# A change to a kernel

A Trainium2 kernel in raw Bass for eight cores. Each change is traced through the code before it is run; then its result is given, and at the end why.

## The inputs

From the reference program:

~~~python
kernel_name = 'mk_adaln_d1_jaxref_1024_7e81a6'
def setup_inputs(seed: int = 0):
    np.random.seed(seed)
    _w = jnp.asarray
    def _L0_attn_setup():
        import jax, jax.numpy as jnp
        import numpy as np
        K_HEADS = 16
        key = jax.random.key(seed)
        k1, k2 = jax.random.split(key)
        z = jax.random.normal(k1, (2, 2048, 1024), dtype=jnp.float32)
        W_qkv = jax.random.normal(k2, (3072, 1024), dtype=jnp.float32) * (1.0 / np.sqrt(1024))
        return {'z': z, 'W_qkv': W_qkv}
    _L0_attn_in = _L0_attn_setup()
    def _L0_ffn_setup():
        import jax, jax.numpy as jnp
        import numpy as np
        HIDDEN = 1024
        INNER = 4096
        def _weight_quant(w):
            scale = 1.0 / jnp.clip(jnp.mean(jnp.abs(w)), 1e-05)
            wq = jnp.clip(jnp.round(w * scale), -1.0, 1.0) / scale
            return w + jax.lax.stop_gradient(wq - w)
        def _act_quant(x):
            scale = 127.0 / jnp.clip(jnp.max(jnp.abs(x), axis=-1, keepdims=True), 1e-05)
            xq = jnp.clip(jnp.round(x * scale), -128.0, 127.0) / scale
            return x + jax.lax.stop_gradient(xq - x)
        def _bitlinear(x, w):
            return jnp.einsum('bsi,oi->bso', _act_quant(x), _weight_quant(w))
        key = jax.random.key(seed)
        k0, k1, k2, k3 = jax.random.split(key, 4)
        x = jax.random.normal(k0, (4, 2048, HIDDEN), dtype=jnp.float32)
        w_gate = jax.random.normal(k1, (INNER, HIDDEN), dtype=jnp.float32) / np.sqrt(HIDDEN)
        w_up = jax.random.normal(k2, (INNER, HIDDEN), dtype=jnp.float32) / np.sqrt(HIDDEN)
        w_down = jax.random.normal(k3, (HIDDEN, INNER), dtype=jnp.float32) / np.sqrt(INNER)
        return {'x': x, 'w_gate': w_gate, 'w_up': w_up, 'w_down': w_down}
    _L0_ffn_in = _L0_ffn_setup()
    _L0_c = _w((lambda *s: np.random.randn(*s).astype(np.float32) * 0.05)(8, 1024))
    _L0_wmod = _w((lambda *s: np.random.randn(*s).astype(np.float32) * 0.05)(1024, 6 * 1024) * (1024 ** -0.5))
    _d = {
        "L0_attn_z": _L0_attn_in["z"],
        "L0_attn_W_qkv": _L0_attn_in["W_qkv"],
        "L0_ffn_w_gate": _L0_ffn_in["w_gate"],
        "L0_ffn_w_up": _L0_ffn_in["w_up"],
        "L0_ffn_w_down": _L0_ffn_in["w_down"],
        "L0_c": _L0_c,
        "L0_wmod": _L0_wmod,
    }
    _x0 = _d["L0_attn_z"]
    _d["L0_attn_z"] = jax.random.normal(jax.random.fold_in(jax.random.key(seed), 1), (8, 2048, 1024), dtype=_x0.dtype)
    del _x0
    return _d
~~~

## The kernel

This version passes the check below. Parts that the changes do not touch are left out, as marked.

~~~python
import numpy as np
import concourse.bass as bass
import concourse.mybir as mybir
from collections import defaultdict, deque, namedtuple
from concourse.bass_utils import run_bass_kernel_spmd
F32 = mybir.dt.float32
BF16 = mybir.dt.bfloat16
I32 = mybir.dt.int32
FP8 = mybir.dt.float8e4
AF = mybir.ActivationFunctionType
ALU = mybir.AluOpType
AX = mybir.AxisListType.X
D, T, NH, DH, NI = 1024, 2048, 16, 64, 4096
NP = NH // 2
NDB = D // 128
RND = 1.5 * 2.0 ** 23
EPS = 1e-5
ROOT = float(127 << 22)
INV_ROOT = float(0x5f3759df)
TOP = 320.0
BANK_GAP = 4
NPT = 8
LAST = 32 * 16
NV = 4
NSTG = 5
VP = 72
ON_POOL = (1, 2, 3)
ON_ACT = (range(8), range(8), range(8), (1, 3, 4, 5, 7))
AV_FIRST, AV_STEP = 4.0, 0.9
Job = namedtuple("Job", "kind a b c n cost bank use")
class Plan:
    def __init__(self):
        self.slots = []
        self.jobs = []
        self.jid = {}
        self.proj = defaultdict(list)
        self.av = defaultdict(list)
        self.div = defaultdict(list)
        self.add = defaultdict(list)
        self.x2 = defaultdict(list)
        self.ln = defaultdict(list)
        self.qn = defaultdict(list)
        self.loads = defaultdict(list)
        self.parts = defaultdict(list)
        self.use = {}
# ... lines 46 to 51 left out
    def bank(self, b):
        self.uses[b] += 1
        return b, self.uses[b]
    def job(self, kind, a, b, c, n, cost, bank):
        j = len(self.jobs)
        self.jobs.append(Job(kind, a, b, c, n, cost, *self.bank(bank)))
        self.jid[(kind, a, b, c)] = j
        if kind == "qk":
            self.sqi[(a, b, c)] = len(self.sqi)
        return j
    def make(self):
        order = [("qk", 0, 1, 0), ("v", 0, 0, 0), ("v", 0, 1, 0),
                 ("qk", 0, 1, 1), ("nm", 0, 1, 0), ("v", 0, 2, 0), ("v", 0, 3, 0),
                 ("qk", 0, 1, 2), ("nm", 0, 1, 1), ("v", 0, 4, 0), ("v", 0, 5, 0),
                 ("qk", 0, 1, 3), ("nm", 0, 1, 2), ("v", 0, 6, 0), ("nm", 0, 1, 3),
                 ("qk", 0, 0, 0), ("v", 0, 7, 0), ("nm", 0, 0, 0)]
        size = {"qk": (8, 1.0), "nm": (1, 1.0), "v": (16, 0.5), "sc": (1, 0.5)}
        ends = [0.0] * 4
        for j, o in enumerate(order):
            self.job(*o, *size[o[0]], j % 4)
            ends[j % 4] = 1e-3 * j
            self.proj[("P", (0, 0, 0, 1, 1, 1, 1, 2, 2, 2, 2, 3, 3, 3, 3, 3, 3, 3)[j])].append(
                (j, 0, self.jobs[j].n))
        ended = len(order)
        queue, st = deque(), {"cur": None, "at": 0, "due": 0.0, "ended": ended, "one": False,
                              "now": 0}
        scaled, meaned = set(), set()
        def put(kind, a, b, c, first=False):
            n, cost = size[kind]
            (queue.appendleft if first else queue.append)((kind, a, b, c, n, cost))
            st["due"] += n * cost
        def run(slot, budget):
            used = 0.0
            while used < budget:
                if st["cur"] is None:
                    if not queue:
                        return
                    if budget < 1e6 and st["now"] - min(ends[:2]) < BANK_GAP:
                        return
                    b = 1 if st["one"] or ends[1] < ends[0] else 0
                    st["cur"], st["at"] = self.job(*queue.popleft(), b), 0
                j = st["cur"]
                J = self.jobs[j]
                i0 = st["at"]
                while st["at"] < J.n and used < budget:
                    st["at"] += 1
                    used += J.cost
                    st["due"] -= J.cost
                self.proj[slot].append((j, i0, st["at"]))
                if st["at"] == J.n:
                    ends[J.bank] = st["now"] if budget < 1e6 else st["now"] + 1e-3 * st["ended"]
                    st["ended"] += 1
                    st["cur"] = None
                    if J.kind == "sc":
                        scaled.add(J.a)
        bg = deque()
        for m in range(2):
            bg.extend(("mean", m, k) for k in range(32))
        bg.append(("sum", 0, 0))
        bg.extend(("mod", 0, k) for k in range(24, 48))
        bg.append(("sum", 1, 0))
# ... lines 113 to 135 left out
        def tick(slot, step, start):
            quiet = step not in quiet_at
            for _ in range(len(later)):
                when, what, last = later.popleft()
                if when <= step and quiet and part(slot, *what):
                    bgs["under"] -= last
                else:
                    later.append((when, what, last))
            if start:
                bgs["credit"] += 1
                bgs["ahead"] = start
            if bgs["credit"] and bg and bgs["under"] < NSTG and not held[bgs["n"] % NSTG]:
                bgs["credit"] -= 1
                bgs["under"] += 1
                kind, m, k = bg.popleft()
                if kind in ("mean", "tern"):
                    b = bgs["n"] % NSTG
                    bgs["n"] += 1
                    held[b] = True
                    self.stg_uses[b] += 1
                    self.piece[(kind, m, k)] = (b, self.stg_uses[b])
                if kind != "sum":
                    self.loads[slot].append((kind, m, k))
                ps = {"mean": ["mean"], "tern": ["p1", "p2"], "mod": ["mod"],
                      "sum": ["sum", "scale"] if m != 1 else ["sum", "vb", "scale"]}[kind]
                for i, p in enumerate(ps):
                    later.append((step + bgs["ahead"] + 3 * i, (p, m, k), i == len(ps) - 1))
        def queue_group(c, q):
            if c + 1 == NP:
                todo = [(c, 0, n) for n in ((1, 2), (3,), (), ())[q]]
            elif q < 3:
                todo = [(c, 0, q + 1), (c + 1, 1, q)]
            else:
                todo = [(c + 1, 1, 3), (c + 1, 0, 0)]
            norm = None
            for t in todo:
                put("qk", *t)
                if norm:
                    put("nm", *norm)
                norm = t
            if c // 2 + 1 < NP // 2:
                put("v", c // 2 + 1, c % 2 * 4 + q, 0)
            if norm:
                put("nm", *norm)
        side, qside, ready, x2 = deque(), deque(), set(), set()
        def ln_stage(slot):
            g, name = side.popleft()
            if name in ("turn0", "turn1", "spread"):
                self.use[(name, g)] = self.bank(0)
            if name == "spread":
                ready.add(g)
            if name:
                self.ln[slot].append((g, name))
        def qn_stage(slot):
            g, name = qside.popleft()
            if name in ("maxT", "spread"):
                self.use[("q" + name, g)] = self.bank(1)
            if name:
                self.qn[slot].append((g, name))
        def norm2(g):
            w = []
            if g == 0:
                a = ([["load"]] + [w] * 9 +
                     [["stat0"], ["stat1"], ["root"], ["unit0", "mul0"], w, w, w, ["add0"], w,
                      ["unit1", "mul1"], w, w, ["max0"], ["size0", "add1"], w, ["round0"], w, w,
                      ["max1"], ["size1"], ["turn0"], ["alpha"], ["round1"], w, w, ["turn1"], w,
                      ["spread"]])
            else:
                a = ([["load"], w, w, ["stat0"], ["stat1"], ["root"], ["unit0"], ["mul0"], ["add0"],
                      ["unit1"], ["mul1"], ["max0"], ["size0", "add1"], w, ["round0"], ["max1"],
                      ["size1", "turn0"], ["alpha"], ["round1"], w, ["turn1"], w, ["spread"]])
            side.extend((g, names) for names in a)
        def ln_stages(slot):
            g, names = side.popleft()
            for name in names:
                side.appendleft((g, name))
                ln_stage(slot)
        def quant(g):
            qside.extend((g, n) for n in
                         ["comb", "", "maxT", "", "spread"] + ["q%d" % i for i in range(16)])
        avs = deque(range(LAST))
        step, began = 0, False
        while avs:
            s, slot = step, ("s", step)
            self.slots.append(slot)
            kt = s % 16
            if s < LAST:
                st["now"] = s
                if kt == 0:
                    run(("g", s), 1e9)
                    queue_group(s // 64, s // 16 % 4)
            while avs and avs[0] // 16 * 16 + AV_FIRST + AV_STEP * (avs[0] % 16) <= s and avs[0] <= s - 2:
                a = avs.popleft()
                self.av[slot].append(a)
                if a % 16 == 15:
                    g = a // 16
# ... lines 232 to 235 left out
                    self.add[at].append(g)
                    at = ("s", s + 5) if g < 31 else ("end",)
                    self.x2[at].append(("store", g))
                    if g + 2 < 32:
                        self.x2[("s", s + 8)].append(("load", g + 2))
            if s < LAST:
                run(slot, st["due"] / max(1, 13 - kt))
            if s >= 29 * 16 and 28 in x2 and not queue and st["cur"] is None:
                if not began:
                    began = True
                    st["one"] = True
                    norm2(0)
                if side:
                    ln_stages(slot)
# ... lines 250 to 260 left out
        def hook_a(slot, rate):
            for _ in range(rate):
                if side:
                    ln_stages(slot)
            if qside:
                qn_stage(slot)
            if bg or later:
                hooks[0] += 3
                bgs["credit"] += 1
                tick(slot, step + hooks[0], 4 if bg else None)
                run(slot, 1e9)
        norm2(1)
        for i in range(16):
            hook_a(("A", 0, i), 2)
        while side:
            ln_stages(("pre", 1))
        quant(0)
# ... lines 278 to 304 left out
    def __init__(self, eng):
        self.eng = eng
        self.seen = {}
    def wait_ge(self, sem, count):
        if self.seen.get(sem.name, 0) < count:
            self.eng.wait_ge(sem, count)
            self.seen[sem.name] = count
def build_nc():
    nc = bass.Bass("TRN2", target_bir_lowering=False)
    plan = Plan()
    def din(name, shape, dt=F32):
        return nc.dram_tensor(name, shape, dt, kind="ExternalInput").ap()
# ... lines 317 to 329 left out
    x2_d = nc.dram_tensor("x2d", [T, D], F32, kind="Internal").ap()
    row_d = nc.dram_tensor("rowd", [4, D], F32, kind="Internal").ap()
    td_d = nc.dram_tensor("td", [128, 32768], FP8, kind="Internal").ap()
    out_d = nc.dram_tensor("out", [T, D], F32, kind="ExternalOutput").ap()
    base = -(-nc.sbuf_base // 32) * 32
    KB = 1024
    def at(name, kb, shape, dt):
        return nc.alloc_sbuf_tensor_at(name, shape, dt, offset=base + int(kb * KB))[:]
# ... lines 338 to 379 left out
    PT = [at("PT%d" % i, o + 2 * i, [128, 1024], BF16) for i in range(NPT)]
# ... lines 381 to 415 left out
    psS = nc.alloc_psum_tensor("psS", [128, 2048], F32)[:]
    psV = nc.alloc_psum_tensor("psV", [128, 1024], F32)[:]
    psA, psD = psV[:, 0:512], psV[:, 512:1024]
    psO = psV.rearrange("p (h x) -> p h x", h=2)[:, :, 0:260].rearrange("p h (t e) -> p h t e", e=65)
    psP = nc.alloc_psum_tensor("psP", [128, 1024], F32)[:]
    psT = psP[:, 0:512].bitcast(BF16)
    def bankS(i):
        return psS[:, i * 512:(i + 1) * 512]
    def bankP(i):
        if i > 1:
            return (psA, psD)[i - 2]
        return psP[:, i * 512:(i + 1) * 512]
    def bc4(ap2):
        return ap2.unsqueeze(1).broadcast_to([128, 4, ap2.shape[1]])
    def bc3(ap2, rep):
        return ap2.unsqueeze(1).broadcast_to([128, rep, ap2.shape[1]])
    def half(hd):
        return slice(64 * hd, 64 * hd + 64)
# ... lines 434 to 450 left out
    pe_turn, pe_proj, pe_score, pe_av = sem("pe_turn"), sem("pe_proj"), sem("pe_score"), sem("pe_av")
# ... lines 452 to 455 left out
    act_sq, act_exp = sem("act_sq"), sem("act_exp")
# ... lines 457 to 465 left out
        sem("v_ty"), sem("v_gup"), sem("v_mab"), sem("v_comb"), sem("v_dg2"), sem("v_vq"), sem("v_ot"))
    own_g = sem("own_g")
    fills, x_normp, q_done, p1_done, xo_done = (
        sem("fills"), sem("x_normp"), sem("q_done"), sem("p1_done"), sem("xo_done"))
    aff, siz = sem("aff"), sem("siz")
    stg_free = [sem("stg_free%d" % i) for i in range(NSTG)]
    jobs, jid = plan.jobs, plan.jid
    def k_ready(c, n):
        J = jobs[jid[("qk", c, 1, n)]]
        return out[J.bank], J.use
    def v_ready(c, u):
        J = jobs[jid[("v", c // 2, u, 0)]]
        return out[J.bank], J.use
    def wm_slot(k):
        return k if k < 16 else k % 6
    def wm_count(k):
        return 16 * sum(wm_slot(i) == wm_slot(k) for i in range(k + 1))
    def wm_before(k):
        return max([i + 1 for i in range(k) if wm_slot(i) == wm_slot(k)], default=0)
    steps = plan.slots
    def tensor_program():
        pe, te = View(nc.tensor), nc.tensor
        def turn(n):
# ... lines 489 to 492 left out
            for db in range(8):
                b = db % 4
                if 8 * n + db >= 4:
                    p = 8 * n + db - 4
                    if p // 8 < 3 or p % 8 in ON_ACT[3]:
                        pe.wait_ge(act_turn, min(p, 24) + sum(i < p % 8 for i in ON_ACT[3]) * (p >= 24) + 1)
                    else:
                        pe.wait_ge(turn_v, sum(i not in ON_ACT[3] for i in range(p % 8)) + 1)
                for i in range(4):
                    t = n * 4 + i
# ... lines 503 to 505 left out
        def take(b, use):
            if use > 1:
                pe.wait_ge(out[b], use - 1)
        def proj(j, i0, i1):
            J = jobs[j]
# ... lines 511 to 545 left out
        def scores(s):
            g, kt = s // 16, s % 16
            c, q = g // 4, g % 4
            b = s % 2
            if s >= 2:
                pe.wait_ge(act_exp, s - 1)
            pe.wait_ge(*k_ready(c, kt // 4))
            pe.wait_ge(q_done, 4 * c + q + 1)
            for hd in range(2):
                ins = te.matmul(bankS(2 * b + hd), Kz[c % 2][hd][:, kt * 128:(kt + 1) * 128],
                                Qz[g % 3][hd], start=True, stop=True)
            ins.then_inc(pe_score, 1)
# ... lines 558 to 575 left out
        def norm2(g, stage):
            if stage[:4] == "turn":
                t = int(stage[4])
                take(*plan.use[(stage, g)])
                pe.wait_ge(ln_rnd, 2 * g + t + 1)
                for k in range(8):
                    ins = te.transpose(psT[:, k * 128:(k + 1) * 128],
                                       hb[:, k * 128:(k + 1) * 128], identb)
                ins.then_inc(pe_lnT, 1)
            elif stage == "spread":
                take(*plan.use[("spread", g)])
                pe.wait_ge(dg_done, g + 1)
                for k in range(2):
                    ins = te.matmul(bankP(0)[:, k * 128:(k + 1) * 128], onesf,
                                    dg1[:, k * 128:(k + 1) * 128], start=True, stop=True)
                ins.then_inc(pe_lnS, 1)
# ... lines 592 to 606 left out
        def between(slot):
            for g, stage in plan.ln[slot]:
                norm2(g, stage)
            for g, stage in plan.qn[slot]:
                quant(g, stage)
            for piece in plan.proj[slot]:
                proj(*piece)
# ... lines 614 to 686 left out
        for slot in steps:
# ... lines 688 to 713 left out
    def scalar_program():
        act, se = View(nc.scalar), nc.scalar
        def spread_out(x):
            var4 = bass.AP(bnm.tensor, 1, [[8, 128], [2, 4]])
            act.wait_ge(x_var, x + 1)
            se.activation(rstd[:, 12 * x:12 * x + 4], var4, AF.Sqrt,
                          bias=cst[:, 0:1]).then_inc(x_sd, 1)
        def turned(n):
            for db in ON_ACT[n]:
                act.wait_ge(pe_turn, 8 * n + db + 1)
                act.wait_ge(avec_done, 1)
                se.activation(hA[:, db * T + n * 512:db * T + (n + 1) * 512], bankS(db % 4),
                              AF.Identity, scale=avec[:, db:db + 1],
                              bias=modv[:, db:db + 1]).then_inc(act_turn, 1)
        def squares(j):
            J = jobs[j]
            if J.kind == "qk":
                sq = plan.sqi[(J.a, J.b, J.c)]
                act.wait_ge(pe_proj, j + 1)
                if sq >= 2:
                    before = [k for k, i in plan.sqi.items() if i == sq - 2][0]
                    act.wait_ge(pe_proj, jid[("nm",) + before] + 1)
                se.activation(sqn[sq % 2], bankP(J.bank), AF.Square).then_inc(act_sq, 1)
        def squared(slot):
            for j, i0, i1 in plan.proj[slot]:
                if i1 == jobs[j].n:
                    squares(j)
        def norm2(g, stage):
            if stage[:4] == "turn" and g:
                t = int(stage[4])
                act.wait_ge(pe_lnT, 2 * g + t + 1)
                if g >= 2:
                    act.wait_ge(pe_up, 16 * (g - 2) + 16)
                se.activation(hq[g % 2].rearrange("p (c t) -> p c t", c=8)[:, :, t * 128:(t + 1) * 128],
                              psT.rearrange("p (c t) -> p c t", c=8), AF.Copy).then_inc(out[0], 1)
        def quant(g, stage):
            if stage[0] == "q":
                i = int(stage[1:])
                act.wait_ge(v_vq, 16 * g + i + 1)
                se.activation(vq[i % 2], vq[i % 2], AF.Identity, bias=cst[:, 1:2]).then_inc(act_off, 1)
                act.wait_ge(act_off, 16 * g + i + 1)
                se.activation(gq[g % 2][:, i * 1024:i * 1024 + 512], vq[i % 2], AF.Identity,
                              bias=cst[:, 2:3]).then_inc(act_gq, 1)
        def between(slot):
# ... lines 758 to 761 left out
            for kind, m, k in plan.parts[slot]:
                if kind == "p2" and (slot[0] != "s" or slot[1] >= LAST):
                    b, use = plan.piece[("tern", m, k)]
                    if m == 2 and k >= 2:
                        act.wait_ge(d_td[k % 2], 16 * (k // 2))
                    act.wait_ge(p1_done, plan.p1i[(m, k)] + 1)
                    dst = tdo[k % 2] if m == 2 else (tg, tu)[m][:, k * 1024:(k + 1) * 1024]
                    se.activation(dst, stg[b], AF.Identity, bias=cst[:, 2:3],
                                  saturate=False).then_inc(stg_free[b], 1)
        def gate_up(g):
            def size_of(i):
                act.wait_ge(v_gup, 16 * g + i + 1)
                se.activation(sg[i % 3], gup[g % 2][:, i * 512:(i + 1) * 512],
                              AF.Abs).then_inc(act_abs, 1)
            for i in range(16):
                act.wait_ge(v_ty, 16 * g + i + 1)
                se.activation(sg[i % 3], sg[i % 3], AF.Silu).then_inc(act_silu, 1)
                if i:
                    size_of(i - 1)
                between(("A", g, i))
            size_of(15)
        se.dma_start(out=cst, in_=cst_d).then_inc(d_const, 16)
        se.dma_start(out=ident, in_=identf_d).then_inc(d_const, 16)
        act.wait_ge(d_const, 32)
        act.wait_ge(d_c, 16)
        se.activation(cB, cB, AF.Silu).then_inc(silu_c, 1)
        spread_out(0)
        act.wait_ge(x_stat, 1)
        for i in range(4):
            se.activation(xin[i], xin[i], AF.Identity, scale=rstd[:, 4 + i:5 + i],
# ... lines 792 to 803 left out
        for slot in steps:
# ... lines 805 to 828 left out
    def vector_program():
        dve, ve = View(nc.vector), nc.vector
        own = [0]
        def then(ins):
            ins.then_inc(own_v, 1)
            own[0] += 1
        def wait_own():
            dve.wait_ge(own_v, own[0])
        def mod_dot(k):
            dve.wait_ge(d_wm[wm_slot(k)], wm_count(k))
            dve.wait_ge(silu_c, 1)
            dve.wait_ge(mod_done, k)
            ve.scalar_tensor_tensor(mjunk, wm[wm_slot(k)], 1.0, cB, ALU.mult, ALU.mult,
                                    accum_out=modv[:, k:k + 1]).then_inc(mod_done, 1)
# ... lines 843 to 874 left out
        def root_newton(y, v, t):
            then(ve.tensor_scalar(y.bitcast(I32), v.bitcast(I32), -0.5, INV_ROOT,
                                  ALU.mult, ALU.add))
            for _ in range(3):
                wait_own()
                then(ve.tensor_mul(t, y, y))
                wait_own()
                then(ve.scalar_tensor_tensor(t, t, -0.5, v, ALU.mult, ALU.mult))
                wait_own()
                then(ve.scalar_tensor_tensor(y, t, 1.5, y, ALU.add, ALU.mult))
        def take_out(j):
            J = jobs[j]
# ... lines 887 to 897 left out
                    dve.wait_ge(pe_score, behind + 1)
                dve.wait_ge(fills, 8)
                ve.tensor_copy(dst[0], bank[half(0), :])
                ve.tensor_copy(dst[1], bank[half(1), :]).then_inc(out[J.bank], 1)
            elif J.kind == "nm":
                c, w, n = J.a, J.b, J.c
                dve.wait_ge(pe_proj, j + 1)
                dve.wait_ge(q_done, sum(jobs[i].kind == "nm" and not jobs[i].b for i in range(j)))
                if w:
                    ve.reduce_max(nkm[:, n:n + 1], bank, axis=AX).then_inc(out[J.bank], 1)
                    if n == 3:
                        dve.wait_ge(out[J.bank], J.use)
                        then(ve.reduce_max(nkm[:, 4:5], nkm[:, 0:4], axis=AX))
# ... lines 911 to 915 left out
                                         ALU.mult).then_inc(km_done, 1)
                else:
                    ve.tensor_scalar(yrt.bitcast(I32), bank.bitcast(I32), 0.5, ROOT,
                                     ALU.mult, ALU.add).then_inc(out[J.bank], 1)
            elif J.kind == "v":
                p, u = J.a, J.b
                dve.wait_ge(pe_proj, j + 1)
                dve.wait_ge(fills, 8)
                for i in range(2):
                    c = 2 * p + i
                    if c >= NV:
                        dve.wait_ge(pe_av, (c - NV) * 64 + 64)
                    dst = Vt[c % NV][:, u * 4 * VP:(u + 1) * 4 * VP].rearrange(
                        "p (k h e) -> p k h e", k=2, h=2)[:, :, :, 0:64]
                    src = bank.rearrange("p (k j h e) -> p k j h e", k=2, j=2, h=2)[:, :, i, :, :]
                    ins = ve.tensor_copy(dst, src)
                ins.then_inc(out[J.bank], 1)
            else:
                ms = mstat[:, 4 * J.a:4 * J.a + 4]
                dve.wait_ge(pe_proj, j + 1)
                ve.tensor_scalar(ms[:, 0:1], bank[:, 0:1], 1.0 / (NI * D), 1e-5, ALU.mult,
                                 ALU.max).then_inc(out[J.bank], 1)
                dve.wait_ge(out[J.bank], J.use)
                ve.reciprocal(ms[:, 1:2], ms[:, 0:1]).then_inc(scale_done, 1)
        def taken_out(slot):
            for j, i0, i1 in plan.proj[slot]:
                if i1 == jobs[j].n:
                    take_out(j)
        def divide(g):
            dve.wait_ge(pe_av, 16 * g + 16)
            rd = Dc.rearrange("p (h t) -> p h t", h=2)
            then(ve.reciprocal(rd, psO[:, :, :, 64]))
            wait_own()
            dve.wait_ge(x2_done, g)
            ve.tensor_tensor(Rt.rearrange("p (t h e) -> p h t e", t=4, h=2), psO[:, :, :, 0:64],
                             rd.unsqueeze(3).broadcast_to([128, 2, 4, 64]),
                             ALU.mult).then_inc(div_done, 1)
        def norm2(g, stage):
            t = int(stage[-1]) if stage[-1].isdigit() else 0
            x = x2n[:, t * 1024:(t + 1) * 1024]
            bank = bankP(0)
            if stage[:4] == "stat":
                dve.wait_ge(d_x2n, 16 * (g + 1))
                ve.bn_stats(lnb[:, 12 * t:12 * t + 6], x[:, 0:512])
                then(ve.bn_stats(lnb[:, 12 * t + 6:12 * t + 12], x[:, 512:1024]))
                wait_own()
                then(ve.bn_aggr(lnm[:, 2 * t:2 * t + 2], lnb[:, 12 * t:12 * t + 12]))
            elif stage == "root":
                mean, var = (lnm.rearrange("p (t e) -> p t e", e=2)[:, :, i] for i in range(2))
                wait_own()
                dve.wait_ge(aff, 2 * g)
                then(ve.tensor_scalar(lnr[:, 4:6], var, EPS, None, ALU.add))
                wait_own()
                root_newton(lnr[:, 0:2], lnr[:, 4:6], lnr[:, 6:8])
                wait_own()
                ve.scalar_tensor_tensor(lnr[:, 2:4], mean, -1.0, lnr[:, 0:2], ALU.mult,
                                        ALU.mult).then_inc(ln_r, 1)
            elif stage[:3] == "max":
                m, f = m1[:, 2 * g + t:2 * g + t + 1], sc1[:, t:t + 1]
                dve.wait_ge(aff, 2 * g + t + 1)
                dve.wait_ge(siz, 2 * (g - 1) + t + 1 if g else 0)
                then(ve.reduce_max(m, x, axis=AX, apply_absolute_value=True))
                wait_own()
                then(ve.tensor_scalar(m, m, EPS, None, ALU.max))
                wait_own()
                then(ve.reciprocal(f, m))
                wait_own()
                ve.tensor_scalar(f, f, 127.0, None, ALU.mult).then_inc(ln_max, 1)
            elif stage[:5] == "round":
                dve.wait_ge(siz, 2 * g + t + 1)
                dve.wait_ge(pe_lnT, 2 * g + t)
                ve.tensor_scalar(hb, x, RND, None, ALU.subtract).then_inc(ln_rnd, 1)
            elif stage[:4] == "turn" and g == 0:
                dve.wait_ge(pe_lnT, t + 1)
                ve.tensor_copy(hq[0].rearrange("p (c t) -> p c t", c=8)[:, :, t * 128:(t + 1) * 128],
                               psT.rearrange("p (c t) -> p c t", c=8)).then_inc(out[0], 1)
            elif stage == "alpha":
                dve.wait_ge(ln_max, 2 * g + 2)
                dve.wait_ge(scale_done, 1)
                then(ve.tensor_scalar(sc1[:, 2:4], m1[:, 2 * g:2 * g + 2], mstat[:, 0:1], 1.0 / 127.0,
                                      ALU.mult, ALU.mult))
                wait_own()
                dve.wait_ge(pe_lnS, g)
                for k in range(2):
                    ins = ve.tensor_scalar(dg1[:, k * 128:(k + 1) * 128], ident, sc1[:, 2 + k:3 + k],
                                           None, ALU.mult)
                ins.then_inc(dg_done, 1)
            elif stage == "spread":
                dve.wait_ge(pe_lnS, g + 1)
                ve.tensor_copy(alB[g % 2], bank[:, 0:256]).then_inc(out[0], 1)
# ... lines 1006 to 1075 left out
        def between(slot):
            for g, stage in plan.ln[slot]:
                norm2(g, stage)
            for g, stage in plan.qn[slot]:
                quant(g, stage)
            background(slot)
            taken_out(slot)
# ... lines 1083 to 1087 left out
            def product(i):
                dve.wait_ge(act_silu, 16 * g + i + 1)
                dve.wait_ge(pe_up, 16 * g + i + 1)
                if i == 0 and g >= 2:
                    dve.wait_ge(pe_down, 16 * (g - 2) + 16)
                ve.tensor_tensor(gb[:, i * 512:(i + 1) * 512], sg[i % 3], bankS(2 + i % 2),
                                 ALU.mult).then_inc(v_gup, 1)
            def maximum(i):
                dve.wait_ge(act_abs, 16 * g + i + 1)
                if i == 0:
                    ve.tensor_copy(mab, sg[i % 3]).then_inc(v_mab, 1)
                else:
                    dve.wait_ge(v_mab, 16 * g + i)
                    ve.tensor_max(mab, mab, sg[i % 3]).then_inc(v_mab, 1)
# ... lines 1102 to 1137 left out
        dve.wait_ge(mod_done, 16)
        ve.tensor_scalar(avec, modv[:, 8:16], 1.0, None, ALU.add).then_inc(avec_done, 1)
        stats(1)
        stats(2)
# ... lines 1142 to 1144 left out
        for db in range(8):
            if db not in ON_ACT[3]:
                dve.wait_ge(pe_turn, 24 + db + 1)
                dve.wait_ge(avec_done, 1)
                ve.tensor_scalar(hA[:, db * T + 1536:db * T + 2048], bankS(db % 4),
                                 avec[:, db:db + 1], modv[:, db:db + 1], ALU.mult,
                                 ALU.add).then_inc(turn_v, 1)
        taken_out(("P", 2))
        taken_out(("P", 3))
# ... lines 1154 to 1158 left out
        for slot in steps:
# ... lines 1160 to 1182 left out
        down(7)
    def gpsimd_program():
        pool, ge = View(nc.gpsimd), nc.gpsimd
        rows = {"tern": 0, "own": 0, "q": 0, "x2": 0}
        def load_wqk(c):
            if c >= 2:
                pool.wait_ge(pe_proj, jid[("qk", c - 2, 0, 3)] + 1)
            ge.dma_start(out=wqk[c % 2], in_=wqk_d[c * 128:(c + 1) * 128, :]).then_inc(d_wqk[c % 2], 16)
        def load_wv(p):
            if p:
                pool.wait_ge(pe_proj, jid[("v", p - 1, 7, 0)] + 1)
            ge.dma_start(out=wv, in_=wv_d[p * 128:(p + 1) * 128, :]).then_inc(d_wv, 16)
        def shift_rows(slot):
            for j, i0, i1 in plan.proj[slot]:
                J = jobs[j]
                if J.kind == "nm" and not J.b and i1 == J.n:
                    c, n = J.a, J.c
                    col = nkm[:, 6 + c % 2:7 + c % 2]
                    qz = Qz[(4 * c + n) % 3]
                    pool.wait_ge(out[J.bank], J.use)
                    pool.wait_ge(km_done, c + 1)
                    pool.wait_ge(p1_done, rows["tern"])
                    pool.wait_ge(x2_done, rows["x2"])
                    pool.wait_ge(q_done, rows["q"])
                    ge.tensor_scalar(qz[0][64:65, :], yrt[64:65, :], col[64:65, :], TOP,
                                     ALU.mult, ALU.add).then_inc(own_g, 1)
                    rows["own"] += 1
                    pool.wait_ge(own_g, rows["own"])
                    ge.tensor_scalar(qz[1][0:1, :], yrt[0:1, :], col[0:1, :], TOP,
                                     ALU.mult, ALU.add).then_inc(q_done, 1)
                    rows["q"] += 1
        def add_residual(g):
# ... lines 1215 to 1223 left out
            pool.wait_ge(d_xr[b], 16 * (g // 2 + 1))
            ge.tensor_tensor(xr[b], xr[b], Rt, ALU.add).then_inc(x2_done, 1)
            rows["x2"] += 1
        def norm2(g, stage):
            t = int(stage[-1]) if stage[-1].isdigit() else 0
            x = x2n[:, t * 1024:(t + 1) * 1024]
            if stage[:4] == "unit":
                pool.wait_ge(ln_r, g + 1)
                pool.wait_ge(q_done, rows["q"])
                ge.tensor_scalar(x, x, lnr[:, t:t + 1], lnr[:, 2 + t:3 + t], ALU.mult,
                                 ALU.add).then_inc(own_g, 1)
                rows["own"] += 1
            elif stage[:3] == "mul":
                pool.wait_ge(own_g, rows["own"])
                pool.wait_ge(d_rowl[1], 16)
                ge.tensor_tensor(x, x, bB, ALU.mult).then_inc(own_g, 1)
                rows["own"] += 1
                mul_at[t] = rows["own"]
            elif stage[:3] == "add":
                pool.wait_ge(own_g, mul_at[t])
                pool.wait_ge(d_rowl[2], 16)
                ge.tensor_tensor(x, x, sB, ALU.add).then_inc(aff, 1)
            elif stage[:4] == "size":
                pool.wait_ge(ln_max, 2 * g + t + 1)
                ge.tensor_scalar(x, x, sc1[:, t:t + 1], RND, ALU.mult, ALU.add).then_inc(siz, 1)
        mul_at = {}
        def background(slot):
# ... lines 1251 to 1263 left out
        def between(slot):
            for g, stage in plan.ln[slot]:
                norm2(g, stage)
            background(slot)
            shift_rows(slot)
        def add_out(n):
            pool.wait_ge(v_ot, n + 1)
            pool.wait_ge(d_xo[n % 3], 16 * (n // 3 + 1))
            ge.tensor_tensor(xo[n % 3], xo[n % 3], ot[n % 2], ALU.add).then_inc(xo_done, 1)
# ... lines 1273 to 1287 left out
        for n in range(1, 4):
# ... lines 1289 to 1291 left out
            for i in range(4):
                xs = xin[n * 4 + i]
                ge.tensor_scalar(xs, xs, rstd[:, 12 * n + 4 + i:12 * n + 5 + i],
                                 rstd[:, 12 * n + 8 + i:12 * n + 9 + i], ALU.mult,
                                 ALU.add).then_inc(x_normp, 1)
        shift_rows(("P", 3))
        for slot in steps:
# ... lines 1299 to 1333 left out
    def sync_program():
        sp, sy = View(nc.sync), nc.sync
        def x_load(t):
            sy.dma_start(out=xin[t], in_=x_d[t * 128:(t + 1) * 128, :]).then_inc(d_x[t], 16)
        def mod_load(k):
            b = wm_slot(k)
            sp.wait_ge(mod_done, wm_before(k))
            sy.dma_start(out=wm[b], in_=wmod_d[k * 128:(k + 1) * 128, :]).then_inc(d_wm[b], 16)
        def block(dram, c, q):
            return bass.AP(dram.tensor, q * 512 * D + c * 128, [[D, 128], [128 * D, 4], [1, 128]])
        def store_row(k):
            sp.wait_ge(*((gav_done, 1), (vb_done, 1), (mod_done, 32), (gbv_done, 1))[k])
            src = (gav, bvec, modv[:, 24:32], gbv)[k]
            sy.dma_start(out=bass.AP(row_d.tensor, k * D, [[8, 128], [1, 8]]),
                         in_=src).then_inc(d_row[k], 16)
        def load_row(k):
            sp.wait_ge(d_row[k], 16)
            if k:
                sp.wait_ge(pe_proj, jid[("qk", 7, 0, 3)] + 1)
            sy.dma_start(out=rowB[k], in_=bass.AP(row_d.tensor, k * D, [[0, 128], [1, D]])).then_inc(
                d_rowl[k], 16)
        def load_xr(g):
            b = g % 2
            c, q = g // 4, g % 4
            sp.wait_ge(d_x2[b], 16 * (g // 2))
            sy.dma_start(out=xr[b].rearrange("p (t e) -> p t e", t=4),
                         in_=block(x_d, c, q)).then_inc(d_xr[b], 16)
        def store_x2(g):
            b = g % 2
            c, q = g // 4, g % 4
            sp.wait_ge(x2_done, g + 1)
            sy.dma_start(out=block(x2_d, c, q),
                         in_=xr[b].rearrange("p (t e) -> p t e", t=4)).then_inc(d_x2[b], 16)
        def residual(slot):
            for what, g in plan.x2[slot]:
                {"store": store_x2, "load": load_xr, "row": store_row, "rowload": load_row}[what](g)
        def norm2(g, stage):
            if stage == "load":
                last = 28 + g // 2
                sp.wait_ge(pe_proj, jid[("qk", 7, 0, 3)] + 1)
                if g == 0:
                    load_row(1)
                sp.wait_ge(d_x2[last % 2], 16 * (last // 2 + 1))
                if g:
                    sp.wait_ge(ln_rnd, 2 * g)
                src = bass.AP(x2_d.tensor, g * 256 * D, [[D, 128], [128 * D, 2], [1, D]])
                sy.dma_start(out=x2n.rearrange("p (t e) -> p t e", t=2), in_=src).then_inc(d_x2n, 16)
                if g == 0:
                    load_row(2)
                    load_row(3)
        def background(slot):
            for kind, m, k in plan.parts[slot]:
                if kind == "p2" and m == 2:
                    b, use = plan.piece[("tern", m, k)]
                    sp.wait_ge(stg_free[b], use)
                    sy.dma_start(out=td_d[:, k * 1024:(k + 1) * 1024],
                                 in_=tdo[k % 2]).then_inc(d_td[k % 2], 16)
            for kind, m, k in plan.loads[slot]:
                if kind == "mod":
                    mod_load(k)
                else:
                    b, use = plan.piece[(kind, m, k)]
                    sp.wait_ge(pe_turn, 32)
                    if b == 4:
                        sp.wait_ge(mod_done, 16)
                    if use > 1:
                        sp.wait_ge(stg_free[b], use - 1)
                    src = (wg_d, wu_d, wd_d)[m]
                    sy.dma_start(out=stg[b], in_=src[:, k * 1024:(k + 1) * 1024]).then_inc(d_stg[b], 16)
        def between(slot):
            for g, stage in plan.ln[slot]:
                norm2(g, stage)
            background(slot)
        def down_loads(n):
            g, dp = n // 4, n % 4
            for k in range(2):
                d = 2 * n + k
                b = d % 4
                if d >= 4:
                    sp.wait_ge(pe_down, 2 * (d - 3))
                if n == 0:
                    for i in range(NSTG):
                        sp.wait_ge(stg_free[i], plan.stg_uses[i])
                if g == 0:
                    for i in range(2):
                        sp.wait_ge(d_td[i], 16 * (2 * d + 2))
                d8 = 2 * dp + k
                sy.dma_start(out=dt8[b], in_=td_d[:, d8 * 4096:(d8 + 1) * 4096]).then_inc(d_dt[b], 16)
            b = n % 3
            sp.wait_ge(d_out[b], 16 * (n // 3))
            sy.dma_start(out=xo[b], in_=out_block(x2_d, n)).then_inc(d_xo[b], 16)
        def out_block(dram, n):
            g, dh, tt = n // 4, n // 2 % 2, n % 2
            return dram[g * 256 + tt * 128:g * 256 + (tt + 1) * 128, dh * 512:(dh + 1) * 512]
        def store(n):
            sp.wait_ge(xo_done, n + 1)
            sy.dma_start(out=out_block(out_d, n), in_=xo[n % 3]).then_inc(d_out[n % 3], 16)
        def down(g):
            for dp in range(4):
                n = 4 * g + dp
                if n + 1 < 32:
                    down_loads(n + 1)
                if n:
                    store(n - 1)
                for i in range(4 if g < 7 else 0):
                    between(("C", g, 4 * dp + i))
# ... lines 1440 to 1457 left out
        for slot in steps:
# ... lines 1459 to 1487 left out
def kernel(L0_attn_z, L0_attn_W_qkv, L0_ffn_w_gate, L0_ffn_w_up, L0_ffn_w_down,
# ... lines 1489 to 1492 left out
    B = z.shape[0]
    ac = np.ascontiguousarray
    W = np.asarray(L0_attn_W_qkv, f32).reshape(NP, 2, 3, DH, NDB, 128)
    W = W.transpose(2, 0, 5, 4, 1, 3).reshape(3, NP, 128, NDB, 128)
    wqk = ac(np.stack([W[0], W[1]], axis=2).reshape(NP * 128, 2048))
    wv = ac(W[2].reshape(4, 2, 128, NDB, 128).transpose(0, 2, 3, 1, 4).reshape(4 * 128, 2048))
    def ffn_in(w):
        return ac(np.asarray(w, f32).reshape(32, 128, NDB, 128).transpose(3, 0, 2, 1)
                  .reshape(128, 32768))
# ... lines 1502 to 1509 left out
    shared = {
# ... lines 1511 to 1514 left out
        "cst": np.tile(np.array([[EPS, RND, -RND, 0.0]], f32), (128, 1)),
# ... lines 1516 to 1529 left out
~~~

## The check

Each version is built for the chip and then run in the instruction-level simulator with its race detector on. The run must end, and the outputs must be finite and agree with the reference within bounds. A version can fail by a data race, a semaphore race, a deadlock, NaN or inf, wrong values, a read of memory that it has not written, or a refusal by the build. The simulator fills memory that was never written with NaN and refuses most reads of bytes that still belong to an earlier tile.

## Change 1, to the kernel above

~~~diff
--- before.py
+++ after.py
@@ -19,6 +19,7 @@
 INV_ROOT = float(0x5f3759df)
 TOP = 320.0
 BANK_GAP = 4
+SUM_GAP = 3
 NPT = 8
 LAST = 32 * 16
 NV = 4
@@ -33,6 +34,7 @@
         self.slots = []
         self.jobs = []
         self.jid = {}
+        self.nth = {}
         self.proj = defaultdict(list)
         self.av = defaultdict(list)
         self.div = defaultdict(list)
@@ -59,6 +61,8 @@
         if kind == "qk":
             self.sqi[(a, b, c)] = len(self.sqi)
         return j
+    def finished(self, j):
+        self.nth[j] = len(self.nth) + 1
     def make(self):
         order = [("qk", 0, 1, 0), ("v", 0, 0, 0), ("v", 0, 1, 0),
                  ("qk", 0, 1, 1), ("nm", 0, 1, 0), ("v", 0, 2, 0), ("v", 0, 3, 0),
@@ -66,44 +70,68 @@
                  ("qk", 0, 1, 3), ("nm", 0, 1, 2), ("v", 0, 6, 0), ("nm", 0, 1, 3),
                  ("qk", 0, 0, 0), ("v", 0, 7, 0), ("nm", 0, 0, 0)]
         size = {"qk": (8, 1.0), "nm": (1, 1.0), "v": (16, 0.5), "sc": (1, 0.5)}
-        ends = [0.0] * 4
         for j, o in enumerate(order):
             self.job(*o, *size[o[0]], j % 4)
-            ends[j % 4] = 1e-3 * j
             self.proj[("P", (0, 0, 0, 1, 1, 1, 1, 2, 2, 2, 2, 3, 3, 3, 3, 3, 3, 3)[j])].append(
                 (j, 0, self.jobs[j].n))
-        ended = len(order)
-        queue, st = deque(), {"cur": None, "at": 0, "due": 0.0, "ended": ended, "one": False,
-                              "now": 0}
-        scaled, meaned = set(), set()
+            self.finished(j)
+        queue, sums = deque(), deque()
+        st = {"cur": None, "at": 0, "due": 0.0, "one": False, "now": 0}
+        free_at = [0.0, 0.0]
+        scaled = set()
         def put(kind, a, b, c, first=False):
             n, cost = size[kind]
             (queue.appendleft if first else queue.append)((kind, a, b, c, n, cost))
             st["due"] += n * cost
-        def run(slot, budget):
+            if kind == "qk":
+                st["due"] += 1.0
+        def free_bank(force):
+            busy = None if st["cur"] is None else self.jobs[st["cur"]].bank
+            open_ = [b for b in ((1,) if st["one"] else (0, 1))
+                     if b != busy and (force or free_at[b] <= st["now"])]
+            return min(open_, key=lambda b: free_at[b]) if open_ else None
+        def ended(J):
+            free_at[J.bank] = st["now"] + (BANK_GAP if J.kind == "qk" else 2)
+            if J.kind == "qk":
+                sums.append((st["now"] + SUM_GAP, (J.a, J.b, J.c)))
+            if J.kind == "sc":
+                scaled.add(J.a)
+        def one(slot, force):
+            if sums and (force or sums[0][0] <= st["now"]):
+                b = free_bank(force)
+                if b is not None:
+                    j = self.job("nm", *sums.popleft()[1], 1, 1.0, b)
+                    self.proj[slot].append((j, 0, 1))
+                    ended(self.jobs[j])
+                    self.finished(j)
+                    st["due"] -= 1.0
+                    return 1.0
+            if st["cur"] is None:
+                b = free_bank(force) if queue else None
+                if b is None:
+                    return 0.0
+                st["cur"], st["at"] = self.job(*queue.popleft(), b), 0
+            j = st["cur"]
+            J = self.jobs[j]
+            i = st["at"]
+            st["at"] += 1
+            st["due"] -= J.cost
+            if self.proj[slot] and self.proj[slot][-1][0] == j:
+                self.proj[slot][-1] = (j, self.proj[slot][-1][1], i + 1)
+            else:
+                self.proj[slot].append((j, i, i + 1))
+            if st["at"] == J.n:
+                st["cur"] = None
+                ended(J)
+                self.finished(j)
+            return J.cost
+        def run(slot, budget, force=False):
             used = 0.0
             while used < budget:
-                if st["cur"] is None:
-                    if not queue:
-                        return
-                    if budget < 1e6 and st["now"] - min(ends[:2]) < BANK_GAP:
-                        return
-                    b = 1 if st["one"] or ends[1] < ends[0] else 0
-                    st["cur"], st["at"] = self.job(*queue.popleft(), b), 0
-                j = st["cur"]
-                J = self.jobs[j]
-                i0 = st["at"]
-                while st["at"] < J.n and used < budget:
-                    st["at"] += 1
-                    used += J.cost
-                    st["due"] -= J.cost
-                self.proj[slot].append((j, i0, st["at"]))
-                if st["at"] == J.n:
-                    ends[J.bank] = st["now"] if budget < 1e6 else st["now"] + 1e-3 * st["ended"]
-                    st["ended"] += 1
-                    st["cur"] = None
-                    if J.kind == "sc":
-                        scaled.add(J.a)
+                did = one(slot, force)
+                if not did:
+                    return
+                used += did
         bg = deque()
         for m in range(2):
             bg.extend(("mean", m, k) for k in range(32))
@@ -167,16 +195,10 @@
                 todo = [(c, 0, q + 1), (c + 1, 1, q)]
             else:
                 todo = [(c + 1, 1, 3), (c + 1, 0, 0)]
-            norm = None
             for t in todo:
                 put("qk", *t)
-                if norm:
-                    put("nm", *norm)
-                norm = t
             if c // 2 + 1 < NP // 2:
                 put("v", c // 2 + 1, c % 2 * 4 + q, 0)
-            if norm:
-                put("nm", *norm)
         side, qside, ready, x2 = deque(), deque(), set(), set()
         def ln_stage(slot):
             g, name = side.popleft()
@@ -222,7 +244,8 @@
             if s < LAST:
                 st["now"] = s
                 if kt == 0:
-                    run(("g", s), 1e9)
+                    while ("nm", s // 64, 0, s // 16 % 4) not in self.jid:
+                        run(("g", s), 1.0, True)
                     queue_group(s // 64, s // 16 % 4)
             while avs and avs[0] // 16 * 16 + AV_FIRST + AV_STEP * (avs[0] % 16) <= s and avs[0] <= s - 2:
                 a = avs.popleft()
@@ -239,8 +262,8 @@
                     if g + 2 < 32:
                         self.x2[("s", s + 8)].append(("load", g + 2))
             if s < LAST:
-                run(slot, st["due"] / max(1, 13 - kt))
-            if s >= 29 * 16 and 28 in x2 and not queue and st["cur"] is None:
+                run(slot, min(max(st["due"] / max(1, 15 - kt), 1.0), 2.0))
+            if s >= 29 * 16 and 28 in x2 and not queue and not sums and st["cur"] is None:
                 if not began:
                     began = True
                     st["one"] = True
@@ -268,7 +291,7 @@
                 hooks[0] += 3
                 bgs["credit"] += 1
                 tick(slot, step + hooks[0], 4 if bg else None)
-                run(slot, 1e9)
+                run(slot, 1e9, True)
         norm2(1)
         for i in range(16):
             hook_a(("A", 0, i), 2)
@@ -469,7 +492,7 @@
         sem("fills"), sem("x_normp"), sem("q_done"), sem("p1_done"), sem("xo_done"))
     aff, siz = sem("aff"), sem("siz")
     stg_free = [sem("stg_free%d" % i) for i in range(NSTG)]
-    jobs, jid = plan.jobs, plan.jid
+    jobs, jid, nth = plan.jobs, plan.jid, plan.nth
     def k_ready(c, n):
         J = jobs[jid[("qk", c, 1, n)]]
         return out[J.bank], J.use
@@ -729,10 +752,10 @@
             J = jobs[j]
             if J.kind == "qk":
                 sq = plan.sqi[(J.a, J.b, J.c)]
-                act.wait_ge(pe_proj, j + 1)
+                act.wait_ge(pe_proj, nth[j])
                 if sq >= 2:
                     before = [k for k, i in plan.sqi.items() if i == sq - 2][0]
-                    act.wait_ge(pe_proj, jid[("nm",) + before] + 1)
+                    act.wait_ge(pe_proj, nth[jid[("nm",) + before]])
                 se.activation(sqn[sq % 2], bankP(J.bank), AF.Square).then_inc(act_sq, 1)
         def squared(slot):
             for j, i0, i1 in plan.proj[slot]:
@@ -901,7 +924,7 @@
                 ve.tensor_copy(dst[1], bank[half(1), :]).then_inc(out[J.bank], 1)
             elif J.kind == "nm":
                 c, w, n = J.a, J.b, J.c
-                dve.wait_ge(pe_proj, j + 1)
+                dve.wait_ge(pe_proj, nth[j])
                 dve.wait_ge(q_done, sum(jobs[i].kind == "nm" and not jobs[i].b for i in range(j)))
                 if w:
                     ve.reduce_max(nkm[:, n:n + 1], bank, axis=AX).then_inc(out[J.bank], 1)
@@ -919,7 +942,7 @@
                                      ALU.mult, ALU.add).then_inc(out[J.bank], 1)
             elif J.kind == "v":
                 p, u = J.a, J.b
-                dve.wait_ge(pe_proj, j + 1)
+                dve.wait_ge(pe_proj, nth[j])
                 dve.wait_ge(fills, 8)
                 for i in range(2):
                     c = 2 * p + i
@@ -932,7 +955,7 @@
                 ins.then_inc(out[J.bank], 1)
             else:
                 ms = mstat[:, 4 * J.a:4 * J.a + 4]
-                dve.wait_ge(pe_proj, j + 1)
+                dve.wait_ge(pe_proj, nth[j])
                 ve.tensor_scalar(ms[:, 0:1], bank[:, 0:1], 1.0 / (NI * D), 1e-5, ALU.mult,
                                  ALU.max).then_inc(out[J.bank], 1)
                 dve.wait_ge(out[J.bank], J.use)
@@ -1186,11 +1209,11 @@
         rows = {"tern": 0, "own": 0, "q": 0, "x2": 0}
         def load_wqk(c):
             if c >= 2:
-                pool.wait_ge(pe_proj, jid[("qk", c - 2, 0, 3)] + 1)
+                pool.wait_ge(pe_proj, nth[jid[("qk", c - 2, 0, 3)]])
             ge.dma_start(out=wqk[c % 2], in_=wqk_d[c * 128:(c + 1) * 128, :]).then_inc(d_wqk[c % 2], 16)
         def load_wv(p):
             if p:
-                pool.wait_ge(pe_proj, jid[("v", p - 1, 7, 0)] + 1)
+                pool.wait_ge(pe_proj, nth[jid[("v", p - 1, 7, 0)]])
             ge.dma_start(out=wv, in_=wv_d[p * 128:(p + 1) * 128, :]).then_inc(d_wv, 16)
         def shift_rows(slot):
             for j, i0, i1 in plan.proj[slot]:
@@ -1349,7 +1372,7 @@
         def load_row(k):
             sp.wait_ge(d_row[k], 16)
             if k:
-                sp.wait_ge(pe_proj, jid[("qk", 7, 0, 3)] + 1)
+                sp.wait_ge(pe_proj, nth[jid[("qk", 7, 0, 3)]])
             sy.dma_start(out=rowB[k], in_=bass.AP(row_d.tensor, k * D, [[0, 128], [1, D]])).then_inc(
                 d_rowl[k], 16)
         def load_xr(g):
@@ -1370,7 +1393,7 @@
         def norm2(g, stage):
             if stage == "load":
                 last = 28 + g // 2
-                sp.wait_ge(pe_proj, jid[("qk", 7, 0, 3)] + 1)
+                sp.wait_ge(pe_proj, nth[jid[("qk", 7, 0, 3)]])
                 if g == 0:
                     load_row(1)
                 sp.wait_ge(d_x2[last % 2], 16 * (last // 2 + 1))
~~~

### Trace

1. Diff, in order.
 - Constant `SUM_GAP = 3`; dict `self.nth`; `finished(j)` numbers jobs by completion.
 - `make`: the prologue jobs call `finished`. `ends` and `meaned` go. `free_at`, `sums`, `free_bank`, `ended(J)`, `one` arrive. A `nm` job may now be placed between pieces of an open `qk` or `v` job, on the other bank of psP.
 - `put` adds 1.0 to `due` per `qk`; `queue_group` no longer queues `nm`.
 - The boundary flush becomes `while ("nm", ...) not in self.jid`. The slot budget is clamped to 1..2. The `norm2(0)` start also needs `not sums`. `hook_a` runs with force.
 - Waits on pe_proj change from `j + 1` to `nth[j]` in ACT squares, DVE nm/v/sc, Pool weight loads, SP row and x2n loads.

2. Does the semaphore arithmetic hold? pe_proj rises when a job's last piece is issued and completes. Matmuls start and complete in program order. With an open job j=40 and a nm j=41 inside it, the nm finishes first: nth[41]=41, nth[40]=42. `finished` is called in the same sequence in which last pieces enter `proj[slot]`, and PE walks `plan.proj[slot]` in list order. Prologue: nth[j]=j+1 for all 18 jobs, as before. So `nth[j]` is the exact count. The old `j + 1` would have been wrong here, so every remaining site matters. All printed sites are converted. The `qk` arm of `take_out` and most of `proj` are left out; whether they hold another such wait cannot be seen.

3. Piece merging. `one` extends the last tuple only if it belongs to j; after a nm, a fresh tuple (j, i, i+1) starts. `squared` and `taken_out` fire on `i1 == J.n`, once per job. nm adds (j, 0, 1) with n=1, so it also fires once.

4. Can a nm land in the bank of the open accumulation, where its `first_mm` would clear the bits? `free_bank` drops `busy`, the bank of `st["cur"]`. With the job open in bank 0, nm gets bank 1. Banks are separate 2 KiB zero regions, so the open group's partial sum survives. Closed by `b != busy`.

5. Bank use counts. `self.bank` is called at creation; a bank is not reassigned until its job has ended in the plan, so creation order per bank equals completion order per bank. `take` waits for `use - 1`; DVE raises out[bank] at the slot where the job finishes. Holds per bank.

6. By hand, one clean group, kt from 0: due = 16 + 2 + 8 = 26, budget 26/15 = 1.73, so two units a slot. qk A fills kt 0..3 in bank 0; free_at[0]=7, sum due at 6. qk B starts at kt 4 in bank 1. At kt 6 no bank is open for nm; at kt 7 nm A takes bank 0 (free again at 9) and B gets one unit. B ends at kt 8: free_at[1]=12, sum due at 11. v starts at kt 9 in bank 0, three half units a slot. nm B runs at kt 12 in bank 1. v ends at kt 14. The group fits before the next boundary. The next one starts on bank 1.

7. Is dropping the full flush safe when a group slips, as a `sc` job put first could make it? The queue is FIFO apart from `sc`. The boundary at group (c, q) forces through nm(c,0,q), hence everything queued before that qk. Group (c-1,3) queues K(c,3), Q(c,0) and, for even c, v7: all K of chunk c precede Q(c,0), so `k_ready` has issued jobs. The v7 can slip into the first group of chunk c. It is read by AV tiles 14 and 15, which start at base + 4 + 12.6, i.e. step 17, after the next boundary at 16, whose flush must finish v7 before qk(c,0,1). A v6 queued one group earlier is finished by the chunk start. `v_ready` closes too.

8. Same slip on Pool: `load_wv` waits for `nth[v(p-1,7)]`. If Pool meets that before `shift_rows` of the boundary while v7 is carried over, q_done would stall PE. The call site is left out. In step 6 v7 ends at kt 14 even without force, and a delay needs a `sc` in that very group. This remains open as a small risk. The same question for `load_wqk(c)`: qk(c-2,0,3) is forced by the q=3 boundary of its chunk, early enough.

9. sqn reuse and a possible ACT/PE cycle: squares for sq waits for nm of sq-2. Can that nm be issued many slots after the qk? A ends kt 3, nm A kt 7, B ends kt 8, the qk after B ends in the next group. So nm(sq-2) precedes. In forced mode sums are tried first, and with force a bank is always offered (bank 1 or 0), so nm goes out right after its qk. No cycle.

10. Order among nm jobs: `sums.popleft` keeps qk order, and nm is atomic, so the DVE count `jobs[i].kind == "nm" and not jobs[i].b for i in range(j)` still equals the nm jobs finished before. yrt is rewritten only after Pool's q_done reaches that number. nkm columns 0..3 are filled before the n==3 reduction, and km_done(c+1) before nm(c+1,0,0). Pool gates on out[J.bank], km_done and q_done, as before.

11. V takeout: v(p+1,0) rewrites Vt slots of chunks 2p-2 and 2p-1, waiting for pe_av 128p. The last AV there is issued at step 128p+2; v starts around kt 9, so the DVE wait meets an issued matmul.

12. Does the boundary loop end? It spins only if `one` returns 0 under force: that needs both banks barred. `st["one"]` is set only with queue, sums and cur empty, at s >= 464. If it is set before 496, nm(7,0,3), queued at 464, is already placed. At 480 the key is nm(7,0,2), queued in group 448. It ends.

13. Tail: LN `turn`/`spread` uses bank 0 from `ln_stages`, which follows `run`; jobs then use bank 1 only. `load` is first, so no LN use of bank 0 shares a slot with a last bank 0 nm. In `hook_a`, quant takes bank 1 before `run`, matching `between`'s order of qn then proj. x2n loads wait for qk(7,0,3) by `nth`, the same event as before.

14. Removed names: `meaned` could be read in the left-out `part`; no printed line uses it. `ended` changes from a count to a function, and its printed uses are all new. No new memory or operand form appears.

15. Weighing. The riskiest new access is the nm matmul inside an open accumulation, closed by `b != busy`, with its counts closed by `nth`. Remaining doubts are an unseen pe_proj wait in the `qk` takeout and the Pool call site of `load_wv`, which would lead to a race or a deadlock. The printed lines are consistent, so the forecast is a pass.

Verdict before the run: it passes the check (chance of passing: 80 in 100).

### Result

The version passed the check. It also gave the right result on a Trainium2 chip.

## Why change 1 passed

A near version failed with a data race:

~~~text
PsumBankConflict: PSUM bank conflict (core 0): Activation READ(psP) and the earlier PE WRITE(psP) both use PSUM bank 7, partitions 0-31, and nothing orders them: the earlier instruction is PE instruction #376 and engine Activation is only synchronized with PE instructions through #367.
Prior Instruction I-620 :  PE Matmult out=[dt.float32@psP_set+512:[[1024, 128], [1, 512]]] in=[dt.bfloat16@hA_102_set+14336:[[16384, 128], [1, 512]], dt.bfloat16@wqk1_127_set+1920:[[2048, 128], [1, 128]]] start_tensor_calc=False stop_tensor_calc=True tile_size=(128, 128) tile_position=(0, 0)  update:S[pe_proj]++1
[cut]
~~~

From that version to this one (the hunks that bear on the fault; 6 others are left out):

~~~diff
--- before.py
+++ after.py
@@ -35,4 +35,5 @@
         self.jobs = []
         self.jid = {}
+        self.nth = {}
         self.proj = defaultdict(list)
         self.av = defaultdict(list)
@@ -61,4 +62,6 @@
             self.sqi[(a, b, c)] = len(self.sqi)
         return j
+    def finished(self, j):
+        self.nth[j] = len(self.nth) + 1
     def make(self):
         order = [("qk", 0, 1, 0), ("v", 0, 0, 0), ("v", 0, 1, 0),
@@ -72,4 +75,5 @@
             self.proj[("P", (0, 0, 0, 1, 1, 1, 1, 2, 2, 2, 2, 3, 3, 3, 3, 3, 3, 3)[j])].append(
                 (j, 0, self.jobs[j].n))
+            self.finished(j)
         queue, sums = deque(), deque()
         st = {"cur": None, "at": 0, "due": 0.0, "one": False, "now": 0}
@@ -100,4 +104,5 @@
                     self.proj[slot].append((j, 0, 1))
                     ended(self.jobs[j])
+                    self.finished(j)
                     st["due"] -= 1.0
                     return 1.0
@@ -119,4 +124,5 @@
                 st["cur"] = None
                 ended(J)
+                self.finished(j)
             return J.cost
         def run(slot, budget, force=False):
@@ -487,5 +493,5 @@
     aff, siz = sem("aff"), sem("siz")
     stg_free = [sem("stg_free%d" % i) for i in range(NSTG)]
-    jobs, jid = plan.jobs, plan.jid
+    jobs, jid, nth = plan.jobs, plan.jid, plan.nth
     def k_ready(c, n):
         J = jobs[jid[("qk", c, 1, n)]]
@@ -747,8 +753,8 @@
             if J.kind == "qk":
                 sq = plan.sqi[(J.a, J.b, J.c)]
-                act.wait_ge(pe_proj, j + 1)
+                act.wait_ge(pe_proj, nth[j])
                 if sq >= 2:
                     before = [k for k, i in plan.sqi.items() if i == sq - 2][0]
-                    act.wait_ge(pe_proj, jid[("nm",) + before] + 1)
+                    act.wait_ge(pe_proj, nth[jid[("nm",) + before]])
                 se.activation(sqn[sq % 2], bankP(J.bank), AF.Square).then_inc(act_sq, 1)
         def squared(slot):
~~~

The easiest break is the meaning of pe_proj. The new `one` may place a `nm` job while a `qk` is open, so jobs finish in a different order from their indices, while pe_proj only counts completed jobs. The code decides: a wait must name the completion rank, `nth[j]`, not `j + 1`.

The first group shows it. The prologue ends with job 17. qk(0,0,1) is job 18 in bank 0, qk(1,1,0) is job 19 in bank 1, and nm(0,0,1) is job 20 in bank 0, finishing before job 19. Then pe_proj reads 20 while job 19 still has pieces to come, although `j + 1` for job 19 is 20. `nth[19]` is 21.

The near version's message fits. The write is a `qk` last piece: psP_set+512, stop set, pe_proj++1, wqk1 at 1920, hA at 14336, so K rows of chunk 1, n 0. Of the printed Activation reads of psP only the `AF.Square` in `squares` can reach that bank, since `psT` is columns 0:512, the other one. Activation is synchronized only through #367, not #376. The passing version records each finish with `self.finished(j)` and waits `act.wait_ge(pe_proj, nth[j])`. The interleaving itself is sound because `b != busy` keeps the `nm` out of the open accumulation's bank; the Trainium skill's PSUM page makes the bank the reach of a start flag's clear.

The trace in hindsight. The forecast was right. Step 2 decided it: its 40/41 example is exactly the near version's fault, and step 6 finds the slot, `nm` at kt 7 inside the second `qk`; its numbers recount correctly. Step 9 is false in "with force a bank is always offered": with `st["one"]` set and a job open in bank 1, `free_bank(True)` returns None. It is harmless, since by then `sums` is empty and no `qk` is queued after step 464. Step 12 gives a false condition for `one` returning 0 under force: an open job always advances and with none open bank 1 is always offered, so 0 comes only when `queue` and `sums` are empty and no job is open. The loop still ends, because a missing `nm` means that its `qk` is queued or open, or that its entry is in `sums`. Steps 2, 8 and 14 met left-out lines (the `qk` take-out, the call site of `load_wv`, `part`). The result settles all three for this plan: no race, deadlock or missing name.

To carry over. When a scheduler change lets one job start and finish inside another, recheck every wait that derives a completion count from the job's creation index, and compare it with the order in which last pieces are issued.
